# A change to a kernel

A Trainium2 kernel in raw Bass. Each change is traced through the code before it is run; then its result is given, and at the end why.

## The inputs

From the reference program:

~~~python
kernel_name = 'mk_perceiver_d1_seqx_r2_9a9650'
~~~

The reference program's inputs, by name, type and shape:

~~~text
x: float32 [16, 64, 512]
ctx_768: float32 [16, 1601, 384]
L0_xattn_ln1_g: float32 [512]
L0_xattn_ln1_b: float32 [512]
L0_xattn_ln2_g: float32 [384]
L0_xattn_ln2_b: float32 [384]
L0_xattn_Wq: float32 [512, 512]
L0_xattn_bq: float32 [512]
L0_xattn_Wk: float32 [384, 512]
L0_xattn_bk: float32 [512]
L0_xattn_Wv: float32 [384, 512]
L0_xattn_bv: float32 [512]
L0_xattn_Wo: float32 [512, 512]
L0_xattn_bo: float32 [512]
L0_attn_Wq: float32 [512, 512]
L0_attn_bq: float32 [512]
L0_attn_Wk: float32 [512, 512]
L0_attn_bk: float32 [512]
L0_attn_Wv: float32 [512, 512]
L0_attn_bv: float32 [512]
L0_attn_Wo: float32 [512, 512]
L0_attn_bo: float32 [512]
L0_attn_rel_emb: float32 [1023, 32]
L0_ffn_W1: float32 [2048, 512]
L0_ffn_b1: float32 [2048]
L0_ffn_W2: float32 [512, 2048]
L0_ffn_b2: float32 [512]
~~~

## The kernel

This version passes the check below. Parts that the changes do not touch are left out, as marked.

~~~python
from contextlib import ExitStack
import concourse.bass as bass
from concourse import mybir
F32 = mybir.dt.float32
F16 = mybir.dt.float16
BF16 = mybir.dt.bfloat16
ALU = mybir.AluOpType
ACT = mybir.ActivationFunctionType
AX = mybir.AxisListType
P = 128
def build_program(nc, A, out, dump=None):
    B, L, D = A["x"].shape
    _, S, DC = A["ctx_768"].shape
    E = A["L0_xattn_Wq"].shape[1]
    ROWS = B * L
    NT = ROWS // P
    KD, KC, KE = D // P, DC // P, E // P
    FT = S // P
    TAIL = S - FT * P
    NJ = FT + 1
# ... lines 21 to 24 left out
    SCALE = float(E) ** -0.5
    EPS = 1e-5
    ctx = ExitStack()
    with ctx:
        def sb(name, shape, dt=F32, stack=ctx):
            return stack.enter_context(nc.sbuf_tensor(name, shape, dt))
        def sem(name):
            return ctx.enter_context(nc.semaphore(name))
        bank = [ctx.enter_context(nc.psum_tensor(f"bank{i}", [P, 512], F32)) for i in range(2)]
        scores_ps = [ctx.enter_context(nc.psum_tensor(f"scores_ps{i}", [P, 1024], F32)) for i in range(2)]
        u_ps = ctx.enter_context(nc.psum_tensor("u_ps", [P, 512], F32))
        max_ps = ctx.enter_context(nc.psum_tensor("max_ps", [P, 512], F32))
        ones_f = sb("ones_f", [P, P])
        ident_f = sb("ident_f", [P, P])
# ... lines 39 to 41 left out
        x_sb = sb("x_sb", [P, NT, D])
        VEC = {}
        rows = 0
        for key, n in (("xattn_ln1_g", KD), ("xattn_ln1_b", KD), ("xattn_bq", KE), ("xattn_bk", KE),
                       ("xattn_ln2_g", KC), ("xattn_ln2_b", KC), ("xattn_bv", KE), ("attn_bq", KD),
                       ("attn_bk", KD), ("ffn_b1", A["L0_ffn_b1"].shape[0] // P)):
            VEC[key] = (rows, n)
            rows += n
        NVEC = rows
        vec_rows = sb("vec_rows", [NVEC, P])
        vec = sb("vec", [P, NVEC])
        vec_s = sb("vec_s", [P, NVEC])
        def cols(key, c):
            return vec_s[:, VEC[key][0] + c:VEC[key][0] + c + 1]
        def col(key, c):
            return vec[:, VEC[key][0] + c:VEC[key][0] + c + 1]
# ... lines 58 to 66 stand in the diff
        AREA = 172 * 1024
        area = sb("area", [P, AREA // 4])
        def carve(at, shape, dt=F32):
            size = 1
            for n in shape[1:]:
                size *= n
            size *= mybir.dt.size(dt)
            assert at % 4 == 0 and at + size <= AREA, (at, size)
            v = area[0:shape[0], at // 4:(at + size + 3) // 4]
            v = v if dt == F32 else v.bitcast(dt)
            if len(shape) > 2:
                letters = "abcde"[:len(shape) - 1]
                v = v.rearrange(f"p ({' '.join(letters)}) -> p {' '.join(letters)}", **{l: n for l, n in zip(letters[1:], shape[2:])})
            return v, at + (size + 3) // 4 * 4
        at = 0
# ... lines 82 to 89 stand in the diff
        DENSE_SMALL = at
        a_f, at = carve(at, [P, KC + 1, 512])
        ln_st = sb("ln_st", [P, NT, 6])
        ln_mv = sb("ln_mv", [P, NT, 2])
        ln_ve = sb("ln_ve", [P, NT])
        ln_r = sb("ln_r", [P, NT])
# ... lines 96 to 100 left out
        NPART = 3
        a_all, at = carve(at, [P, B, NPART * KC + 1, L], BF16)
        raw = pair([P, NJ, DC])
# ... lines 104 to 115 stand in the diff
        ve = pair([P, NJ])
# ... lines 117 to 123 stand in the diff
        mxa, at = carve(at, [P, L])
        mxb, at = carve(at, [P, L])
        mx, at = carve(at, [P, P])
        mq, at = carve(at, [L, 1])
        mbc, at = carve(at, [P, L])
        rz, at = carve(at, [P, L])
        F = A["L0_ffn_b1"].shape[0]
        KF = F // P
        H = D // A["L0_attn_rel_emb"].shape[1]
        DH = D // H
        HC = P // DH
        HP = H // 2
        REL = 2 * L
        MAXP = (A["L0_attn_rel_emb"].shape[0] + 1) // 2
        at = 0
        awq, at = carve(at, [P, KD, D])
        awk, at = carve(at, [P, KD, D])
        awv, at = carve(at, [P, KD, D])
        awo, at = carve(at, [P, KD, D])
        assert at <= DENSE_KEPT
        at = DENSE_SMALL
        w1T, at = carve(at, [P, KD, F], F16)
        w2T, at = carve(at, [P, KF, D], F16)
        rel_rows, at = carve(at, [REL, HC, DH])
        relbd, at = carve(at, [P, HC, REL])
        xbo, at = carve(at, [P, D])
        abo, at = carve(at, [P, D])
        fb2, at = carve(at, [P, D])
        abv, at = carve(at, [P, HP * DH])
        small, at = carve(at, [P, 64])
        BUF = at
        wraw, at = carve(at, [P, 4 * F])
        wneg, at = carve(at, [P, 4 * F], F16)
        wter, at = carve(at, [P, 4 * F], F16)
        at = BUF
        c2T, at = carve(at, [P, KC, P])
        yn, at = carve(at, [P, D])
        yT, at = carve(at, [P, KD, P])
        q2T, at = carve(at, [P, KD, P])
        kbd, at = carve(at, [P, KD, 2, HC, L])
        vbd, at = carve(at, [P, HP, 2, 2, DH])
        gs, at = carve(at, [P, H, REL])
        rsk, at = carve(at, [P, H, L])
        ssb, at = carve(at, [P, H, L])
        psb, at = carve(at, [P, H, L])
        ptT, at = carve(at, [P, HP, P])
        ctxT, at = carve(at, [P, KD, P])
        zn, at = carve(at, [P, D])
        zh, at = carve(at, [P, KD, P], F16)
        zl, at = carve(at, [P, KD, P], F16)
        gf, at = carve(at, [P, KF, P])
        gh, at = carve(at, [P, KF, P], F16)
        gl, at = carve(at, [P, KF, P], F16)
        xb2, at = carve(at, [P, D])
        ot, at = carve(at, [P, D])
        xc, at = carve(at, [P, D])
        zc, at = carve(at, [P, D])
# ... lines 181 to 184 left out
        ksc = sb("ksc", [P, KD])
        rows16, _ = carve(at, [P, 6, H]); at = _
        skew = nc.dram_tensor("skew", (P, H * REL), F32, kind="Internal").ap()
# ... lines 188 to 194 stand in the diff
            sub_done exp_done ph_ready pl_ready pv_done rz_ready c_ready out_stored
            dense_loaded rows_loaded w_loaded zeros_done rel_ps rel_step ab_step sum_ps ternary_step turned_w_ps turned_w
            c2_ready o_ps o_taken yT_ps yT_taken q2_ps q2_taken k2_ps k2_taken v2_ps v2_taken
            g_ps g_taken g_stored r_loaded s_ps s_step clip_done radd_done rowmax_done rowsub_done rowexp_done rowsum_done
            inv_step pn_done pt_ps pt_taken ctx_ps ctx_taken ao_ps ao_taken zT_ps zh_taken zT_taken f_ps gelu_done
            gh_ready gl_ready0 gl_ready1 out_ps out_ready x1_step st1 ag1 va1 rs1 y_ready st2 ag2 va2 rs2 z_ready xb_ready
# ... lines 201 to 211 stand in the diff
        OUT_S = OUT_WQT + KE
# ... lines 213 to 225 stand in the diff
            return (k, 0) if u == 1 else (k - 1, 1)
        def after(k, u):
            return (k, 1) if u == 0 else (k + 1, 0)
        def turned(u, j):
            return bank[(u + j) % 2][:, 0:KC * P].bitcast(F16).rearrange("p (h c k) -> p h c k", h=2, c=KC)
# ... lines 231 to 234 left out
        def at_least(eng, semaphore, value):
            if not (isinstance(value, int) and value <= 0):
                eng.wait_ge(semaphore, value)
        def wait_alone(eng, semaphore, value):
            eng.wait_ge(s["ident_ready"], 1)
# ... lines 240 to 245 left out
        def run_dense(eng, step):
            step(0, True, False, False)
            step(1, True, True, False)
            step(2, True, True, True)
            with eng.Fori(3, NT) as t:
                step(t, True, True, True)
            step(NT, False, True, True)
            step(NT + 1, False, False, True)
# ... lines 254 to 265 stand in the diff
                js = [j for j in GROUPS[g] if j < FT]
                sp.dma_start(raw[u][:, js[0]:js[-1] + 1, :], full[:, js[0]:js[-1] + 1, :]).then_inc(raw_loaded[u][g], 16)
                if g == NG - 1:
                    tail = ctx_in[n, FT * P:S, :] if isinstance(n, int) else ctx_in[bass.ds(n, 1), FT * P:S, :].squeeze(0)
# ... lines 270 to 275 stand in the diff
            for g in range(NG):
                load_group(1, 1, g)
            def load_a(n, u):
                sp.dma_start(acur[u][:, :, :], a_all[:, n, :, :] if isinstance(n, int) else
                             a_all[:, bass.ds(n, 1), :, :].squeeze(1)).then_inc(acur_loaded[u], 16)
# ... lines 281 to 294 stand in the diff
            first_rel = MAXP - 1 - L
            for h in range(HC):
                sp.dma_start(rel_rows[:, h, :], A["L0_attn_rel_emb"][first_rel:first_rel + REL, :]).then_inc(s["rows_loaded"], 16)
            for dst, key in ((xbo, "xattn_bo"), (abo, "attn_bo"), (fb2, "ffn_b2")):
                sp.dma_start(dst, A["L0_" + key].partition_broadcast(P)).then_inc(s["rows_loaded"], 16)
            bv = A["L0_attn_bv"].rearrange("(hp two d) -> two hp d", two=2, d=DH)
            for v in range(2):
                sp.dma_start(abv[v * L:(v + 1) * L, :].rearrange("p (hp d) -> p hp d", d=DH), bv[v].partition_broadcast(L)).then_inc(s["rows_loaded"], 16)
            sp.dma_start(wraw[:, :].rearrange("p (c e) -> p c e", c=KF), A["L0_ffn_W1"].rearrange("(c p) e -> p c e", p=P)).then_inc(s["w_loaded"], 16)
            sp.wait_ge(s["ternary_step"], 5)
            sp.dma_start(wraw[:, :].rearrange("p (c e) -> p c e", c=KD), A["L0_ffn_W2"].rearrange("(c p) e -> p c e", p=P)).then_inc(s["w_loaded"], 16)
            def skew_store(t):
                at_least(sp, s["radd_done"], t)
                sp.wait_ge(s["g_taken"], KD * (t + 1))
                sp.dma_start(skew, gs.rearrange("p h r -> p (h r)")).then_inc(s["g_stored"], 16)
            def skew_load(t):
                sp.wait_ge(s["g_stored"], 16 * (t + 1))
                for v in range(2):
                    src = bass.AP(tensor=skew.tensor, offset=v * L * H * REL + L - 1, ap=[[H * REL - 1, L], [REL, H], [1, L]])
                    sp.dma_start(rsk[v * L:(v + 1) * L, :, :], src).then_inc(s["r_loaded"], 16)
# ... lines 315 to 326 left out
        def _(pool):
# ... lines 328 to 341 left out
            def rstd(k, u, g):
# ... lines 343 to 348 left out
                pool.tensor_tensor(nb[u][:, sl], nb[u][:, sl], rs[u][:, sl], ALU.mult).then_inc(s["nb_ready"], 1)
            def low_part(k, u, j):
# ... lines 351 to 353 left out
                pool.tensor_tensor(xl[u][0:m, j, :], raw[u][0:m, j, :], xh[u][0:m, j, :], ALU.subtract).then_inc(s["lo_ready"], 1)
            def p_low(k, u):
                n = 2 * k + u
                pool.wait_ge(s["ph_ready"], n + 1)
                pool.tensor_tensor(pl[u][:, :, :], pf[u][:, :, :], ph[u][:, :, :], ALU.subtract).then_inc(s["pl_ready"], 1)
            def step(k, u, first=False, last=False):
                for j in range(NJ):
                    low_part(k, u, j)
                    if j == 1:
                        rstd(k, u, 1)
                    if j == 5:
                        rstd(k, u, 2)
                    if j == 9 and not last:
                        rstd(*after(k, u), 0)
                    if j == 10 and not first:
# ... lines 369 to 375 stand in the diff
                step(k, 1)
            step(B // 2 - 1, 0)
            step(B // 2 - 1, 1, last=True)
            p_low(B // 2 - 1, 1)
            def pw(a, b, t, var, done):
                pool.wait_ge(s[var], t + 1)
                pool.tensor_tensor(sm(b), sm(a), minus_half[:, 0:1], ALU.pow).then_inc(s[done], 1)
            pool.affine_select(out=anti_f[:, :], in_=ones_f[:, :], compare_op=ALU.is_equal, fill=0.0, base=-(P - 1),
                               pattern=[[1, P]], channel_multiplier=1).then_inc(s["rel_step"], 1)
            pool.wait_ge(s["c_ready"], B)
            pool.wait_ge(s["rows_loaded"], 16 * (HC + 5))
            pool.tensor_tensor(xbo, xbo, xvo_bias, ALU.add).then_inc(s["xb_ready"], 1)
            pool.wait_ge(s["xb_ready"], 1)
            for t in range(NT):
                pool.tensor_tensor(x_sb[:, t, :], x_sb[:, t, :], xbo, ALU.add).then_inc(s["xb_ready"], 1)
            def dense(t, c1, c2, c3):
                if c1:
                    pw(VE1, RS1, t, "va1", "rs1")
                if c2:
# ... lines 395 to 397 left out
                    pool.tensor_tensor(xb2, zc, fb2, ALU.add).then_inc(s["xb2_ready"], 1)
            run_dense(pool, dense)
        @block.scalar
        def _(act):
            act.wait_ge(s["ident_ready"], 1)
            act.copy(ident_h[:, :], ident_f[:, :]).then_inc(s["ident_ready"], 1)
            act.copy(ones_h[:, :], ones_f[:, :]).then_inc(s["ident_ready"], 1)
# ... lines 405 to 464 stand in the diff
                act.wait_ge(s["nb_ready"], NG * n + GROUP_OF[j] + 1)
                act.activation(raw[u][0:m, j, :], raw[u][0:m, j, :], ACT.Identity, bias=nb[u][0:m, j:j + 1],
                               scale=rs[u][0:m, j:j + 1]).then_inc(s["xn_done"], 1)
            def high_part(k, u, j):
# ... lines 469 to 472 left out
                act.copy(xh[u][0:m, j, :], raw[u][0:m, j, :]).then_inc(s["hi_ready"], 1)
            def exps(k, u):
                n = 2 * k + u
                act.wait_ge(s["sub_done"], n + 1)
                act.activation(pf[u][:, :, :], pf[u][:, :, :], ACT.Exp, bias=0.0, scale=1.0).then_inc(s["exp_done"], 1)
            def p_high(k, u):
# ... lines 479 to 487 stand in the diff
                        exps(*before(k, u))
# ... lines 489 to 496 stand in the diff
            step(B // 2 - 1, 0)
            step(B // 2 - 1, 1)
            exps(B // 2 - 1, 1)
            p_high(B // 2 - 1, 1)
            def gelus(t, half):
                for f4 in range(2 * half, 2 * half + 2):
# ... lines 503 to 505 left out
                    for f in range(4):
                        act.activation(gf[:, 4 * f4 + f, :], FBANK[f4][:, f * P:(f + 1) * P], ACT.Gelu, bias=col("ffn_b1", 4 * f4 + f),
                                       scale=1.0).then_inc(s["gelu_done"], 1)
            def row_exp(t):
                act.wait_ge(s["rowsub_done"], t + 1)
                act.activation(psb, ssb, ACT.Exp, bias=0.0, scale=1.0).then_inc(s["rowexp_done"], 1)
# ... lines 512 to 516 left out
            def yT_out(t):
# ... lines 518 to 520 left out
            def qk_out(t):
# ... lines 522 to 525 left out
                for m in range(KD):
                    for h in range(HC):
                        act.activation(kbd[h * DH:(h + 1) * DH, m, :, h, :],
                                       ww[h * DH:(h + 1) * DH, m * P:(m + 1) * P].rearrange("p (b j) -> p b j", b=2), ACT.Identity,
                                       bias=ksc[h * DH:(h + 1) * DH, m:m + 1], scale=DH ** -0.5).then_inc(s["k2_taken"], 1)
# ... lines 531 to 558 left out
        def _(pe):
            pe.wait_ge(s["ident_ready"], 3)
            pe.wait_ge(s["vec_loaded"], 16 * len(VEC))
            pe.transpose(max_ps[:, 0:NVEC], vec_rows[:, :], ident_f[0:NVEC, 0:NVEC]).then_inc(s["vec_T"], 1)
            pe.wait_ge(s["wk_loaded"], 16)
            for e in range(KE):
                for c in range(KC):
                    ins = pe.transpose(tb[e][:, c * P:(c + 1) * P], wk[:, c, e * P:(e + 1) * P], ident_f[:, :])
                ins.then_inc(s["prep_ps"], 1)
            pe.wait_ge(s["wq_loaded"], 16)
            for e in range(KE):
                pe.wait_ge(s["prep_out"], e + 1)
                for c in range(KD):
                    ins = pe.transpose(tb[e][:, c * P:(c + 1) * P], wq[:, c, e * P:(e + 1) * P], ident_f[:, :])
                ins.then_inc(s["prep_ps"], 1)
            pe.wait_ge(s["vec_ready"], 2)
            for n, (w, vec_key, kk) in enumerate(((wk, "xattn_ln2_b", KC), (wq, "xattn_ln1_b", KD))):
                for e in range(KE):
                    for c in range(kk):
# ... lines 578 to 599 stand in the diff
                    pe.wait_ge(s["ln_done"], NT + t + 1)
                    at_least(pe, s["yT_out"], t - 2)
# ... lines 602 to 644 stand in the diff
                at_least(pe, s["evac_done"], NJ * n + j - 1)
                tp = turned(u, j)
                for h, src in enumerate((xh, xl)):
                    for c in range(KC):
                        ins = pe.transpose(tp[:, h, c, 0:m], src[u][0:m, j, c * P:(c + 1) * P], ident_h[0:m, 0:m])
                ins.then_inc(s["tp_ready"], 1)
            def scores(k, u, j):
                n, m = 2 * k + u, P if j < FT else TAIL
# ... lines 653 to 658 stand in the diff
                    w = min(BANKT, NJ - j)
                    o = scores_ps[u][:, j * L:(j + w) * L].rearrange("p (t q) -> p t q", t=w)
                    pe.matmul(o, sel_b[:, :], acur[u][:, NPART * KC, :].unsqueeze(1).to_broadcast([P, w, L]),
# ... lines 662 to 670 left out
            def turn_max(k, u):
                pe.wait_ge(s["max_all"], 2 * k + u + 1)
                pe.transpose(max_ps[:, 0:P], mx[:, :], ident_f[:, :]).then_inc(s["maxT_ready"], 1)
# ... lines 674 to 677 left out
            def products(k, u, js):
# ... lines 679 to 682 left out
                for j in js:
# ... lines 684 to 689 left out
                    for b in (ph, pl):
                        ins = pe.matmul(u_ps[:, KC * L:(KC + 1) * L], ones_h[0:m, :], b[u][0:m, j, :], start=False,
                                        stop=(j == NJ - 1 and b is pl), skip_group_check=True)
# ... lines 693 to 698 stand in the diff
                    elif done:
                        scores(*before(k, u), NJ - 1)
                    if done:
                        if j == 1:
                            turn_max(*before(k, u))
                        if j == 2:
# ... lines 705 to 710 stand in the diff
                step(k, 0)
                step(k, 1)
            step(B // 2 - 1, 0)
            step(B // 2 - 1, 1)
            scores(B // 2 - 1, 1, NJ - 1)
# ... lines 716 to 719 left out
            pe.wait_ge(s["c_ready"], B)
# ... lines 721 to 724 left out
            pe.transpose(ws[0:1, 256:384], sm(BMAX), ident_f[:, :]).then_inc(s["rel_ps"], 1)
# ... lines 726 to 873 left out
        def _(dve):
# ... lines 875 to 886 left out
            def variances(k, u, g):
# ... lines 888 to 890 left out
                dve.tensor_scalar(nb[u][:, sl], mv[u][:, sl, 0], -1.0, None, ALU.mult).then_inc(s["negmu_ready"], 1)
                dve.tensor_scalar(ve[u][:, sl], mv[u][:, sl, 1], EPS, None, ALU.add).then_inc(s["var_ready"], 1)
# ... lines 893 to 898 left out
            dve.wait_ge(s["vec_T"], 1)
            dve.tensor_copy(vec[:, :], max_ps[:, 0:NVEC]).then_inc(s["vec_ready"], 1)
            dve.tensor_scalar(vec_s[:, :], max_ps[:, 0:NVEC], SCALE, None, ALU.mult).then_inc(s["vec_ready"], 1)
# ... lines 902 to 904 left out
            def row_stats(i, h):
                src = (x_sb, y)[i]
# ... lines 907 to 913 stand in the diff
                for t in half:
                    dve.wait_ge(s["ln_stat"], NT * i + t + 1)
                    dve.bn_aggr(ln_mv[:, t, :], ln_st[:, t, :]).then_inc(s["ln_aggr"], 1)
                dve.wait_ge(s["ln_aggr"], NT * i + half[-1] + 1)
                dve.tensor_scalar(ln_ve[:, half[0]:half[-1] + 1], ln_mv[:, half[0]:half[-1] + 1, 1], EPS, None, ALU.add).then_inc(s["ln_var"], 1)
            def row_norm(i, h):
                src = (x_sb, y)[i]
                dve.wait_ge(s["ln_rstd"], 2 * i + h + 1)
                for t in range(NT // 2 * h, NT // 2 * (h + 1)):
                    dve.tensor_scalar(y[:, t, :], src[:, t, :], ln_mv[:, t, 0:1], ln_r[:, t:t + 1], ALU.subtract,
                                      ALU.mult).then_inc(s["ln_done"], 1)
# ... lines 925 to 929 left out
            row_stats(1, 1)
# ... lines 931 to 955 stand in the diff
                    dve.wait_ge(s["bn_done"], NJ * (2 * ahead[0] + ahead[1]) + ahead[2] + 1)
                dve.wait_ge(s["tp_ready"], NJ * n + j + 1)
                at_least(dve, s["score_done"], NJ * n + j - 1)
# ... lines 959 to 988 left out
            def context(k, u):
# ... lines 990 to 993 left out
                dve.tensor_tensor(cT[:, :, bass.ds(n * L, L)], u_ps[:, 0:KC * L].rearrange("p (c q) -> p c q", q=L),
                                  rz[:, :].unsqueeze(1).to_broadcast([P, KC, L]), ALU.mult).then_inc(s["c_ready"], 1)
            def step(k, u, done=2, last=False):
                for j in range(NJ):
                    ahead = (k, u, NJ - 1) if j == 0 else None if last else (*after(k, u), j - 1)
                    if ahead:
                        stats(*ahead)
                    if done and j == 1:
                        max_rest(*before(k, u))
                    evacuate(k, u, j, ahead)
                    if ahead:
                        gather(*ahead)
                    if done:
                        if j == 1:
                            max_of_query(*before(k, u))
                        if j == 3:
                            copy_max(*before(k, u))
                            subtract_max(*before(k, u))
                    if j == 8 and done == 2:
# ... lines 1013 to 1020 stand in the diff
                step(k, 1)
            step(B // 2 - 1, 0)
            step(B // 2 - 1, 1, last=True)
            K = B // 2 - 1
# ... lines 1025 to 1035 left out
            dve.wait_ge(s["c_ready"], B)
            dve.wait_ge(s["pl_ready"], B)
            dve.tensor_reduce(sm(BMAX), vec[:, VEC["ffn_b1"][0]:VEC["ffn_b1"][0] + KF], AX.X, ALU.max, apply_absolute_value=True).then_inc(s["ab_step"], 1)
# ... lines 1039 to 1052 left out
            for w in range(2):
# ... lines 1054 to 1071 left out
                for o in range(nout):
                    for c8 in range(0, nin, 8 if nin > 4 else 4):
                        n8 = min(8, nin)
                        dve.wait_ge(s["turned_w_ps"], GW * w + i + 1)
                        dst = w1T[:, o, c8 * P:(c8 + n8) * P] if w == 0 else w2T[:, o, :]
# ... lines 1077 to 1081 left out
            def c2(t):
                at_least(dve, s["o_ps"], t)
                src = cT[:, :, t * P:(t + 1) * P] if isinstance(t, int) else cT[:, :, bass.ds(t * P, P)]
# ... lines 1085 to 1199 left out
~~~

## The check

Each version is built for the chip and then run in the instruction-level simulator with its race detector on. The run must end, and the outputs must be finite and agree with the reference within bounds. A version can fail by a data race, a semaphore race, a deadlock, NaN or inf, wrong values, a read of memory that it has not written, or a refusal by the build. The simulator fills memory that was never written with NaN and refuses most reads of bytes that still belong to an earlier tile.

## Change 1, to the kernel above

~~~diff
--- before.py
+++ after.py
@@ -58,9 +58,7 @@
         yT_all = sb("yT_all", [P, KD, ROWS])
         cT = yT_all[:, 0:KC, :]
         sel_b = sb("sel_b", [P, P], BF16)
-        s_vec = sb("s_vec", [P, KE])
         t_vec = sb("t_vec", [P, KE])
-        r_vec = sb("r_vec", [P, KD])
         u_const = sb("u_const", [P, KC])
         c_const = sb("c_const", [P, 1])
         sv_vec = sb("sv_vec", [P, KE])
@@ -82,8 +80,11 @@
         wq, at = carve(at, [P, KD, E])
         wk, at = carve(at, [P, KC, E])
         wqT, at = carve(at, [P, KE, D])
-        wkT, at = carve(at, [P, KE, DC])
-        wqk, at = carve(at, [P, KD, DC])
+        wkT, at = carve(at, [P, KE, DC + 1])
+        wqk, at = carve(at, [P, KD, DC + 1])
+        xwo, _ = carve(0, [P, KE, D])
+        xwv, _ = carve(KD * E * 4, [P, KC, E])
+        wvT, _ = carve((KD + KC) * E * 4, [P, KE, DC])
         DENSE_KEPT = at
         xwvo, at = carve(at, [P, KC, D])
         xvo_bias, at = carve(at, [P, D])
@@ -104,12 +105,8 @@
         y, _ = carve(at - NJ * DC * 4, [P, NT, D])
         xh, xl = [None, None], [None, None]
         for i in range(2):
-            xv_at = at
             xh[i], at = carve(at, [P, NJ, DC], F16)
             xl[i], at = carve(at, [P, NJ, DC], F16)
-        xwv, xv_at = carve(xv_at, [P, KC, E])
-        xwo, xv_at = carve(xv_at, [P, KE, D])
-        assert xv_at <= at
         xT = pair([P, 2, KC, P], F16)
         st = pair([P, NJ, 6])
         mv = pair([P, NJ, 2])
@@ -117,7 +114,6 @@
         rs = pair([P, NJ])
         nb = pair([P, NJ])
         acur = pair([P, NPART * KC + 1, L], BF16)
-        wvT, _ = carve(at, [P, KE, DC])
         pf = pair([P, NJ, L])
         ph = pair([P, NJ, L], F16)
         pl = pair([P, NJ, L], F16)
@@ -188,7 +184,7 @@
         anti_f = sb("anti_f", [P, P])
         ws, wr, ww = bank[0], bank[1], max_ps
         gbank = [scores_ps[1][:, 0:512], scores_ps[1][:, 512:1024]]
-        names = """consts_ready ident_ready vec_loaded vec_T vec_ready x_loaded wq_loaded wk_loaded
+        names = """consts_ready ident_ready vec_loaded vec_T vec_ready wq_loaded wk_loaded
             ln_stat ln_aggr ln_var ln_rstd ln_done xT_ready yT_out prep_ps prep_out uc_ready a_fp32 a_part
             xvo_loaded wo_ps wo_out sel_ready raw_tail_zero bn_done aggr_done var_ready negmu_ready rstd_ready nb_ready xn_done hi_ready lo_ready
             tp_ready evac_done score_done max_a max_b max_tail max_all maxT_ready maxq_ready maxbc_ready maxbc_copied
@@ -201,11 +197,11 @@
             xb2_ready stored ab2_step""".split()
         s = {n: sem(n) for n in names}
         raw_loaded = [[sem(f"raw_loaded{u}{g}") for g in range(NG)] for u in range(2)]
+        x_loaded = [sem(f"x_loaded{h}") for h in range(2)]
         acur_loaded = [sem(f"acur_loaded{u}") for u in range(2)]
         ctx_in = A["ctx_768"]
         NAF = NPART * (KC + 1)
         tb = [scores_ps[0][:, 0:512], scores_ps[0][:, 512:1024], scores_ps[1][:, 0:512], scores_ps[1][:, 512:1024]]
-        ub = [tb, [bank[0], bank[1], max_ps, u_ps]]
         xb3 = [bank[0], bank[1], max_ps]
         OUT_WKT = KE
         OUT_WQT = OUT_WKT + KE
@@ -213,13 +209,13 @@
         OUT_T = OUT_S + KE
         OUT_QK = OUT_T + KD
         OUT_UC = OUT_QK + 1
-        OUT_R = OUT_UC + KD
-        OUT_C = OUT_R + 1
+        OUT_C = OUT_UC + 1
         WO_S = KE
         WO_VT = WO_S + KE
         WO_VO = WO_VT + KC
-        WO_B = WO_VO + 1
-        WOP = 1 + KE + KC + 1
+        FOLD_PIECES = KC + 1
+        PIECES = FOLD_PIECES + 1 + KE + KC + 1
+        piece_bank = [tb[2], tb[3], u_ps]
         FBANK = [wr, ww, wr, ww]
         GW = 2 * KD
         def before(k, u):
@@ -254,12 +250,12 @@
         block = ctx.enter_context(nc.Block())
         @block.sync
         def _(sp):
-            for t in range(NT):
-                sp.dma_start(x_sb[:, t, :], A["x"].rearrange("b l d -> (b l) d")[t * P:(t + 1) * P, :]).then_inc(s["x_loaded"], 16)
+            sp.dma_start(wk[:, :, :], A["L0_xattn_Wk"].rearrange("(c p) e -> p c e", p=P)).then_inc(s["wk_loaded"], 16)
+            sp.dma_start(wq[:, :, :], A["L0_xattn_Wq"].rearrange("(c p) e -> p c e", p=P)).then_inc(s["wq_loaded"], 16)
             for key, (r, n) in VEC.items():
                 sp.dma_start(vec_rows[r:r + n, :], A["L0_" + key].rearrange("(c p) -> c p", p=P)).then_inc(s["vec_loaded"], 16)
-            sp.dma_start(wk[:, :, :], A["L0_xattn_Wk"].rearrange("(c p) e -> p c e", p=P)).then_inc(s["wk_loaded"], 16)
-            sp.dma_start(wq[:, :, :], A["L0_xattn_Wq"].rearrange("(c p) e -> p c e", p=P)).then_inc(s["wq_loaded"], 16)
+            for t in range(NT):
+                sp.dma_start(x_sb[:, t, :], A["x"].rearrange("b l d -> (b l) d")[t * P:(t + 1) * P, :]).then_inc(x_loaded[t // (NT // 2)], 16)
             def load_group(n, u, g):
                 full = ctx_in[n, 0:FT * P, :] if isinstance(n, int) else ctx_in[bass.ds(n, 1), 0:FT * P, :].squeeze(0)
                 full = full.rearrange("(p j) d -> p j d", j=FT)
@@ -270,6 +266,7 @@
                     sp.dma_start(raw[u][0:TAIL, FT, :], tail).then_inc(raw_loaded[u][g], 16)
             for g in range(NG):
                 load_group(0, 0, g)
+            sp.wait_ge(s["prep_ps"], 2 * KE + KD + 4)
             sp.dma_start(xwv, A["L0_xattn_Wv"].rearrange("(c p) e -> p c e", p=P)).then_inc(s["xvo_loaded"], 16)
             sp.dma_start(xwo, A["L0_xattn_Wo"].rearrange("(c p) e -> p c e", p=P)).then_inc(s["xvo_loaded"], 16)
             sp.wait_ge(s["xT_ready"], NT)
@@ -281,14 +278,17 @@
             sp.wait_ge(s["a_part"], NAF)
             load_a(0, 0)
             load_a(1, 1)
-            sp.wait_ge(s["a_part"], 2 * NAF)
-            with sp.Fori(0, B // 2 - 1) as k:
+            def load_next(k):
                 for u in range(2):
                     for g in range(NG):
                         wait_alone(sp, s["lo_ready"], NJ * 2 * k + NJ * u + GROUPS[g][-1] + 1)
                         load_group(2 * k + 2 + u, u, g)
                     wait_alone(sp, s["score_done"], NJ * 2 * k + NJ * (u + 1))
                     load_a(2 * k + 2 + u, u)
+            load_next(0)
+            sp.wait_ge(s["a_part"], 2 * NAF)
+            with sp.Fori(1, B // 2 - 1) as k:
+                load_next(k)
             sp.wait_ge(s["c_ready"], B)
             for dst, key in ((awq, "attn_Wq"), (awk, "attn_Wk"), (awv, "attn_Wv"), (awo, "attn_Wo")):
                 sp.dma_start(dst, A["L0_" + key].rearrange("(c p) e -> p c e", p=P)).then_inc(s["dense_loaded"], 16)
@@ -369,7 +369,6 @@
                         p_low(*before(k, u))
             rstd(0, 0, 0)
             step(0, 0, first=True)
-            pool.wait_ge(s["wo_ps"], WOP)
             step(0, 1)
             with pool.Fori(1, B // 2 - 1) as k:
                 step(k, 0)
@@ -405,60 +404,53 @@
             act.wait_ge(s["vec_ready"], 2)
             for e in range(KE):
                 act.wait_ge(s["prep_ps"], e + 1)
-                act.copy(wkT[:, e, :], tb[e][:, 0:DC]).then_inc(s["prep_out"], 1)
+                act.copy(wkT[:, e, 0:DC], tb[e][:, 0:DC]).then_inc(s["prep_out"], 1)
             for e in range(KE):
                 act.wait_ge(s["prep_ps"], KE + e + 1)
                 act.copy(wqT[:, e, :], tb[e]).then_inc(s["prep_out"], 1)
             act.wait_ge(s["prep_ps"], 2 * KE + 2)
             for e in range(KE):
-                act.activation(s_vec[:, e:e + 1], u_ps[:, e:e + 1], ACT.Identity, bias=col("xattn_bk", e), scale=1.0).then_inc(s["prep_out"], 1)
+                act.activation(wkT[:, e, DC:DC + 1], u_ps[:, e:e + 1], ACT.Identity, bias=col("xattn_bk", e), scale=1.0).then_inc(s["prep_out"], 1)
             act.wait_ge(s["prep_ps"], 2 * KE + 2)
             for e in range(KE):
                 act.activation(t_vec[:, e:e + 1], u_ps[:, KE + e:KE + e + 1], ACT.Identity, bias=col("xattn_bq", e), scale=1.0).then_inc(s["prep_out"], 1)
             for c in range(KD):
                 act.wait_ge(s["prep_ps"], 2 * KE + 3 + c)
-                act.activation(wqk[:, c, :], tb[c][:, 0:DC], ACT.Identity, bias=0.0, scale=col("xattn_ln1_g", c)).then_inc(s["prep_out"], 1)
-            act.wait_ge(s["prep_ps"], 2 * KE + KD + 5)
+                act.activation(wqk[:, c, :], tb[c][:, 0:DC + 1], ACT.Identity, bias=0.0, scale=col("xattn_ln1_g", c)).then_inc(s["prep_out"], 1)
+            act.wait_ge(s["prep_ps"], 2 * KE + KD + 4)
             act.copy(u_const[:, :], u_ps[:, 8:8 + KC]).then_inc(s["prep_out"], 1)
-            act.wait_ge(s["prep_ps"], 2 * KE + KD + 4)
-            for c in range(KD):
-                act.activation(r_vec[:, c:c + 1], u_ps[:, 12 + c:13 + c], ACT.Identity, bias=0.0, scale=col("xattn_ln1_g", c)).then_inc(s["prep_out"], 1)
-            act.wait_ge(s["prep_ps"], 2 * KE + KD + 5)
             act.copy(c_const[:, :], u_ps[:, 16:17]).then_inc(s["prep_out"], 1)
             def rows_out(h):
                 for t in range(NT // 2 * h, NT // 2 * (h + 1)):
                     act.wait_ge(s["xT_ready"], t + 1)
                     act.copy(yT_all[:, :, t * P:(t + 1) * P], xb3[t % 3][:, :].rearrange("p (c r) -> p c r", c=KD)).then_inc(s["yT_out"], 1)
-            def parts_out(h):
+            def parts_out(h, part):
                 HB = 512 // L
-                for part in range(NPART):
-                    for c in range(KC + 1):
-                        i = (KC + 1) * part + c
-                        act.wait_ge(s["a_fp32"], NAF * h + i + 1)
-                        if c < KC:
-                            dst = a_all[:, h * HB:(h + 1) * HB, KC * part + c, :]
-                            act.copy(dst, a_f[:, c, :].rearrange("p (b l) -> p b l", l=L)).then_inc(s["a_part"], 1)
-                        else:
-                            r = slice((0, 64, 96)[part], P)
-                            act.copy(a_all[r, h * HB:(h + 1) * HB, NPART * KC, :],
-                                     a_f[r, c, :].rearrange("p (b l) -> p b l", l=L)).then_inc(s["a_part"], 1)
-            def xvo_out():
-                act.wait_ge(s["wo_ps"], 1)
-                for e in range(KE):
-                    act.activation(sv_vec[:, e:e + 1], tb[3][:, e:e + 1], ACT.Identity, bias=col("xattn_bv", e), scale=1.0).then_inc(s["wo_out"], 1)
-                for e in range(KE):
-                    act.wait_ge(s["wo_ps"], e + 2)
-                    act.copy(wvT[:, e, :], tb[e][:, P:P + DC]).then_inc(s["wo_out"], 1)
-                for m in range(KC):
-                    act.wait_ge(s["wo_ps"], KE + m + 2)
-                    act.activation(xwvo[:, m, :], tb[m], ACT.Identity, bias=0.0, scale=col("xattn_ln2_g", m)).then_inc(s["wo_out"], 1)
-                act.wait_ge(s["wo_ps"], WOP)
-                act.copy(xvo_bias, tb[3]).then_inc(s["wo_out"], 1)
+                for c in range(KC + 1):
+                    act.wait_ge(s["a_fp32"], NAF * h + (KC + 1) * part + c + 1)
+                    if c < KC:
+                        dst = a_all[:, h * HB:(h + 1) * HB, KC * part + c, :]
+                        act.copy(dst, a_f[:, c, :].rearrange("p (b l) -> p b l", l=L)).then_inc(s["a_part"], 1)
+                    else:
+                        r = slice((0, 64, 96)[part], P)
+                        act.copy(a_all[r, h * HB:(h + 1) * HB, NPART * KC, :],
+                                 a_f[r, c, :].rearrange("p (b l) -> p b l", l=L)).then_inc(s["a_part"], 1)
+            def piece_out(i):
+                src = piece_bank[i % 3]
+                i -= FOLD_PIECES
+                act.wait_ge(s["wo_ps"], i + 1)
+                if i == 0:
+                    for e in range(KE):
+                        act.activation(sv_vec[:, e:e + 1], src[:, e:e + 1], ACT.Identity, bias=col("xattn_bv", e), scale=1.0).then_inc(s["wo_out"], 1)
+                elif i <= KE:
+                    act.copy(wvT[:, i - 1, :], src[:, 0:DC]).then_inc(s["wo_out"], 1)
+                elif i <= KE + KC:
+                    act.activation(xwvo[:, i - KE - 1, :], src[:, :], ACT.Identity, bias=0.0,
+                                   scale=col("xattn_ln2_g", i - KE - 1)).then_inc(s["wo_out"], 1)
+                else:
+                    act.copy(xvo_bias, src[:, :]).then_inc(s["wo_out"], 1)
             rows_out(0)
             rows_out(1)
-            parts_out(0)
-            parts_out(1)
-            xvo_out()
             def norm(k, u, j):
                 n = 2 * k + u
                 m = P if j < FT else TAIL
@@ -479,9 +471,19 @@
                 n = 2 * k + u
                 act.wait_ge(s["exp_done"], n + 1)
                 act.copy(ph[u][:, :, :], pf[u][:, :, :]).then_inc(s["ph_ready"], 1)
-            def step(k, u, first=False):
+            def step(k, u, first=False, extra=None):
                 for j in range(NJ):
                     norm(k, u, j)
+                    if extra == 0:
+                        if j in (3, 4, 5):
+                            parts_out(0, j - 3)
+                        if j - 3 >= FOLD_PIECES:
+                            piece_out(j - 3)
+                    if extra == 1:
+                        if j < 3:
+                            piece_out(NJ + j - 3)
+                        if j in (3, 6, 9):
+                            parts_out(1, j // 3 - 1)
                     if j >= 1:
                         high_part(k, u, j - 1)
                     if j == 8 and not first:
@@ -489,8 +491,8 @@
                     if j == 9 and not first:
                         p_high(*before(k, u))
                 high_part(k, u, NJ - 1)
-            step(0, 0, first=True)
-            step(0, 1)
+            step(0, 0, first=True, extra=0)
+            step(0, 1, extra=1)
             with act.Fori(1, B // 2 - 1) as k:
                 step(k, 0)
                 step(k, 1)
@@ -578,22 +580,18 @@
                         ins = pe.matmul(u_ps[:, KE * n + e:KE * n + e + 1], w[:, c, e * P:(e + 1) * P], col(vec_key, c),
                                         start=(c == 0), stop=(c == kk - 1))
                 ins.then_inc(s["prep_ps"], 1)
-            pe.wait_ge(s["prep_out"], OUT_WQT)
+            pe.wait_ge(s["prep_out"], OUT_S)
             for c in range(KD):
                 for e in range(KE):
-                    ins = pe.matmul(tb[c][:, 0:DC], wqT[:, e, c * P:(c + 1) * P], wkT[:, e, :], start=(e == 0), stop=(e == KE - 1))
+                    ins = pe.matmul(tb[c][:, 0:DC + 1], wqT[:, e, c * P:(c + 1) * P], wkT[:, e, :], start=(e == 0), stop=(e == KE - 1))
                 ins.then_inc(s["prep_ps"], 1)
             pe.wait_ge(s["prep_out"], OUT_T)
             for m in range(KC):
                 for e in range(KE):
                     ins = pe.matmul(u_ps[:, 8 + m:9 + m], wkT[:, e, m * P:(m + 1) * P], t_vec[:, e:e + 1], start=(e == 0), stop=(e == KE - 1))
             ins.then_inc(s["prep_ps"], 1)
-            for c in range(KD):
-                for e in range(KE):
-                    ins = pe.matmul(u_ps[:, 12 + c:13 + c], wqT[:, e, c * P:(c + 1) * P], s_vec[:, e:e + 1], start=(e == 0), stop=(e == KE - 1))
-            ins.then_inc(s["prep_ps"], 1)
             for e in range(KE):
-                ins = pe.matmul(u_ps[:, 16:17], t_vec[:, e:e + 1].to_broadcast([P, P]), s_vec[:, e:e + 1], start=(e == 0), stop=(e == KE - 1))
+                ins = pe.matmul(u_ps[:, 16:17], t_vec[:, e:e + 1].to_broadcast([P, P]), wkT[:, e, DC:DC + 1], start=(e == 0), stop=(e == KE - 1))
             ins.then_inc(s["prep_ps"], 1)
             def turn_rows(h):
                 for t in range(NT // 2 * h, NT // 2 * (h + 1)):
@@ -602,43 +600,47 @@
                     for c in range(KD):
                         ins = pe.transpose(xb3[t % 3][:, c * P:(c + 1) * P], y[:, t, c * P:(c + 1) * P], ident_f[:, :])
                     ins.then_inc(s["xT_ready"], 1)
-            def fold(h):
-                pe.wait_ge(s["yT_out"], NT // 2 * (h + 1))
-                pe.wait_ge(s["prep_out"], OUT_C)
-                rhs = [yT_all[:, c, h * 512:(h + 1) * 512] for c in range(KD)]
-                for m in range(KC):
-                    for c in range(KD):
-                        ins = pe.matmul(ub[h][m][:, :], wqk[:, c, m * P:(m + 1) * P], rhs[c], start=(c == 0), stop=(c == KD - 1))
-                    ins.then_inc(s["uc_ready"], 1)
+            def fold(h, m, dst):
+                if m == 0:
+                    pe.wait_ge(s["yT_out"], NT // 2 * (h + 1))
+                    pe.wait_ge(s["prep_out"], OUT_C)
                 for c in range(KD):
-                    ins = pe.matmul(ub[h][KC][:, :], r_vec[:, c:c + 1].to_broadcast([P, P]), rhs[c], start=(c == 0), stop=(c == KD - 1))
+                    w = wqk[:, c, m * P:(m + 1) * P] if m < KC else wqk[:, c, DC:DC + 1].to_broadcast([P, P])
+                    ins = pe.matmul(dst[:, :], w, yT_all[:, c, h * 512:(h + 1) * 512], start=(c == 0), stop=(c == KD - 1))
                 ins.then_inc(s["uc_ready"], 1)
+            def piece(i):
+                dst = piece_bank[i % 3]
+                if i < 2:
+                    pe.wait_ge(s["a_fp32"], KC + 1)
+                elif 3 <= i < 3 + FOLD_PIECES:
+                    pe.wait_ge(s["a_fp32"], NAF + i - 2)
+                elif i >= 3 + FOLD_PIECES:
+                    pe.wait_ge(s["wo_out"], KE + i - 3 - FOLD_PIECES)
+                if i < FOLD_PIECES:
+                    fold(1, i, dst)
+                    return
+                i -= FOLD_PIECES
+                if i == 0:
+                    pe.wait_ge(s["xvo_loaded"], 32)
+                    for e in range(KE):
+                        for c in range(KC):
+                            ins = pe.matmul(dst[:, e:e + 1], xwv[:, c, e * P:(e + 1) * P], col("xattn_ln2_b", c), start=(c == 0), stop=(c == KC - 1))
+                elif i <= KE:
+                    for c in range(KC):
+                        ins = pe.transpose(dst[:, c * P:(c + 1) * P], xwv[:, c, (i - 1) * P:i * P], ident_f[:, :])
+                elif i <= KE + KC:
+                    m = i - KE - 1
+                    pe.wait_ge(s["wo_out"], WO_VT)
+                    for e in range(KE):
+                        ins = pe.matmul(dst[:, :], wvT[:, e, m * P:(m + 1) * P], xwo[:, e, :], start=(e == 0), stop=(e == KE - 1))
+                else:
+                    for e in range(KE):
+                        ins = pe.matmul(dst[:, :], sv_vec[:, e:e + 1].to_broadcast([P, P]), xwo[:, e, :], start=(e == 0), stop=(e == KE - 1))
+                ins.then_inc(s["wo_ps"], 1)
             turn_rows(0)
-            fold(0)
+            for m in range(KC + 1):
+                fold(0, m, tb[m])
             turn_rows(1)
-            fold(1)
-            pe.wait_ge(s["xvo_loaded"], 32)
-            pe.wait_ge(s["a_fp32"], KC + 1)
-            for e in range(KE):
-                for c in range(KC):
-                    ins = pe.matmul(tb[3][:, e:e + 1], xwv[:, c, e * P:(e + 1) * P], col("xattn_ln2_b", c), start=(c == 0), stop=(c == KC - 1))
-            ins.then_inc(s["wo_ps"], 1)
-            for e in range(KE):
-                if e == KE - 1:
-                    pe.wait_ge(s["wo_out"], WO_S)
-                for c in range(KC):
-                    ins = pe.transpose(tb[e][:, (c + 1) * P:(c + 2) * P], xwv[:, c, e * P:(e + 1) * P], ident_f[:, :])
-                ins.then_inc(s["wo_ps"], 1)
-            pe.wait_ge(s["wo_out"], WO_VT)
-            for m in range(KC):
-                for e in range(KE):
-                    ins = pe.matmul(tb[m], wvT[:, e, m * P:(m + 1) * P], xwo[:, e, :], start=(e == 0), stop=(e == KE - 1))
-                ins.then_inc(s["wo_ps"], 1)
-            for e in range(KE):
-                ins = pe.matmul(tb[3], sv_vec[:, e:e + 1].to_broadcast([P, P]), xwo[:, e, :], start=(e == 0), stop=(e == KE - 1))
-            ins.then_inc(s["wo_ps"], 1)
-            pe.wait_ge(s["a_fp32"], NAF + KC + 1)
-            pe.wait_ge(s["wo_out"], WO_B)
             def turn(k, u, j):
                 n, m = 2 * k + u, P if j < FT else TAIL
                 pe.wait_ge(s["lo_ready"], NJ * n + j + 1)
@@ -653,6 +655,9 @@
                 if j == 0:
                     if isinstance(n, int) and n == 0:
                         pe.wait_ge(s["sel_ready"], 4)
+                        pe.wait_ge(s["a_fp32"], KC + 1)
+                    if isinstance(n, int) and n == 1:
+                        pe.wait_ge(s["wo_out"], WO_VO + 1)
                     at_least(pe, s["sub_done"], n - 1)
                     pe.wait_ge(acur_loaded[u], 16 * (k + 1))
                 if j % BANKT == 0:
@@ -693,6 +698,8 @@
                     ins.then_inc(s["pv_done"], 1)
             def step(k, u, done=2):
                 for j in range(NJ):
+                    if isinstance(k, int) and k == 0 and u == 0 and j == 0:
+                        pe.wait_ge(s["yT_out"], NT)
                     turn(k, u, j)
                     if j >= 1:
                         scores(k, u, j - 1)
@@ -705,6 +712,8 @@
                             spread_max(*before(k, u))
                     if j in PV_AT and PV_AT[j][0] <= done:
                         products(*back(k, u, PV_AT[j][0]), PV_AT[j][1])
+                    if not done:
+                        piece(j)
             step(0, 0, done=0)
             step(0, 1, done=1)
             with pe.Fori(1, B // 2 - 1) as k:
@@ -907,7 +916,7 @@
                 half = range(NT // 2 * h, NT // 2 * (h + 1))
                 for t in half:
                     if i == 0:
-                        dve.wait_ge(s["x_loaded"], 16 * (t + 1))
+                        dve.wait_ge(x_loaded[h], 16 * (NT // 2))
                     else:
                         dve.wait_ge(s["ln_done"], t + 1)
                     dve.bn_stats(ln_st[:, t, :], src[:, t, :]).then_inc(s["ln_stat"], 1)
@@ -931,25 +940,26 @@
             row_norm(1, 0)
             row_norm(1, 1)
             early_stats()
-            def parts(h):
+            def weights(h, c, src):
+                dve.wait_ge(s["uc_ready"], (KC + 1) * h + c + 1)
+                at_least(dve, s["a_part"], NAF * h)
+                if c < KC:
+                    ins = dve.tensor_scalar(a_f[:, c, :], src[:, :], u_const[:, c:c + 1], cols("xattn_ln2_g", c), ALU.add, ALU.mult)
+                else:
+                    ins = dve.tensor_scalar(a_f[:, c, :], src[:, :], c_const[:, :], SCALE, ALU.add, ALU.mult)
+                ins.then_inc(s["a_fp32"], 1)
+            def leave(h, part):
                 HB = 512 // L
                 for c in range(KC + 1):
-                    dve.wait_ge(s["uc_ready"], (KC + 1) * h + c + 1)
-                    at_least(dve, s["a_part"], NAF * h)
-                    if c < KC:
-                        ins = dve.tensor_scalar(a_f[:, c, :], ub[h][c][:, :], u_const[:, c:c + 1], cols("xattn_ln2_g", c), ALU.add, ALU.mult)
-                    else:
-                        ins = dve.tensor_scalar(a_f[:, c, :], ub[h][c][:, :], c_const[:, :], SCALE, ALU.add, ALU.mult)
-                    ins.then_inc(s["a_fp32"], 1)
-                for part in range(1, NPART):
-                    for c in range(KC + 1):
-                        dve.wait_ge(s["a_part"], NAF * h + (KC + 1) * (part - 1) + c + 1)
-                        r = slice(0, P) if c < KC else slice((0, 64, 96)[part], P)
-                        f = a_f[r, c, :].rearrange("p (b l) -> p b l", l=L)
-                        dve.tensor_tensor(f, f, a_all[r, h * HB:(h + 1) * HB, KC * (part - 1) + c if c < KC else NPART * KC, :],
-                                          ALU.subtract).then_inc(s["a_fp32"], 1)
-            parts(0)
-            parts(1)
+                    dve.wait_ge(s["a_part"], NAF * h + (KC + 1) * (part - 1) + c + 1)
+                    r = slice(0, P) if c < KC else slice((0, 64, 96)[part], P)
+                    f = a_f[r, c, :].rearrange("p (b l) -> p b l", l=L)
+                    dve.tensor_tensor(f, f, a_all[r, h * HB:(h + 1) * HB, KC * (part - 1) + c if c < KC else NPART * KC, :],
+                                      ALU.subtract).then_inc(s["a_fp32"], 1)
+            for c in range(KC + 1):
+                weights(0, c, tb[c])
+            for part in range(1, NPART):
+                leave(0, part)
             def evacuate(k, u, j, ahead):
                 n, m = 2 * k + u, P if j < FT else TAIL + 1
                 if ahead:
@@ -1013,8 +1023,11 @@
                         context(*back(k, u, 2))
                     if j == 9:
                         max_first(k, u)
+                    if done == 0 and 1 <= j <= FOLD_PIECES:
+                        weights(1, j - 1, piece_bank[(j - 1) % 3])
+                    if done == 1 and j in (3, 6):
+                        leave(1, j // 3)
             step(0, 0, done=0)
-            dve.wait_ge(s["wo_ps"], WOP)
             step(0, 1, done=1)
             with dve.Fori(1, B // 2 - 1) as k:
                 step(k, 0)
~~~

### Trace

**Step 1. Hunks in order.**
- SBUF vectors: `s_vec` and `r_vec` go.
- Area: `wkT` and `wqk` widen to DC+1. `xwo`, `xwv` and `wvT` become overlays at byte 0, KD·E·4 and (KD+KC)·E·4. Their old overlays on `xh[1]/xl[1]` and after `acur` go.
- Names: `x_loaded` becomes two semaphores. `ub`, `OUT_R`, `WO_B` and `WOP` go; `FOLD_PIECES`, `PIECES` and `piece_bank` come.
- sync: weights load before x, a `prep_ps` wait stands before the xvo loads, and `load_next(0)` is peeled.
- pool: the `WOP` wait goes.
- scalar: the s column goes into `wkT`; `parts_out` and `piece_out` move inside steps (0,0) and (0,1).
- tensor: the r fold becomes a column of `wqk`; `fold(1)` and the Wv/Wo work become `piece(j)` in step (0,0); new waits in `scores` and `step`.
- vector: the x wait; `parts` is split into `weights` and `leave`; the `WOP` wait goes.

**Step 2. Sizes.** The `two`/`L` views with 128 partitions give L=64. Two halves of 512 rows give B=16, NT=8. `tb[e][:, P:P+DC]` in one bank and four `ub` banks give KC=3, DC=384. KD=KE=4. Then FOLD_PIECES=4 and PIECES=4+1+4+3+1=13, NAF=12. `piece(j)` and `piece_out(NJ + j - 3)` pair exactly when NJ=13, which fits `scores_ps` (13·64 ≤ 1024), so 13 is used.

**Step 3. Do the overlays collide?** wq takes 0–8192, wk to 14336, wqT to 22528, wkT (4·385·4=6160) to 28688, wqk to 34848. `xwo` covers wq exactly, `xwv` covers wk, and `wvT` (6144 B) lies inside wqT. Readers of wq and wk are the transposes and the u_ps matmuls, all at or before `prep_ps` 10. SP waits `2 * KE + KD + 4` = 16, later than all of them. wqT's last reader is the wqk product (`prep_ps` 14), and wvT is written only after a later `wo_ps`.

Area total: DENSE_SMALL 43040, a_f to 51232, a_all to 71712, raw to 111648, xh/xl to 151584, xT to 154656, statistics to 155800, acur to 158360, pf/ph/pl to 171672, mxa through rz to 173212. The limit is 176128. The printed carves leave 2916 B and the growth is only 32 B, so space holds. `DENSE_KEPT` ≥ 32768 still holds.

**Step 4. Prep counts.** PE: 4+4+2+4+1+1 = 16, agreeing with ACT's final wait. ACT: 4+4+4+4+4+1+1 = 22, and OUT_C = 20+1+1 = 22. Is the s column ready for the 385-column product? ACT writes `wkT[:, e, DC:DC+1]` as increments 9–12, and PE waits `OUT_S`=12. The output is 1540 B, inside a bank. Does PE write u_ps while ACT reads t? PE waits `OUT_T` first. u_const and c_const are read after 16, when PE is finished with u_ps. r = Wq·s times ln1_g is the same as before, because `wqk` is scaled by `ln1_g` over all 385 columns.

**Step 5. x semaphores.** Four DMAs each add 16 to `x_loaded[h]`; the wait is 64. Only the full sum passes; the Trainium skill's DMA page warns that two DMAs in flight that share a semaphore can fill a smaller count.

**Step 6. Piece banks.** The rotation is tb[2], tb[3], u_ps.
- Pieces 0 and 1 wait `a_fp32`≥4: `weights(0,2)` and `weights(0,3)` have read those banks. Piece 2 uses u_ps, last read by c_const before OUT_C.
- Piece 3 waits 13 = `weights(1,0)`, the reader of piece 0. Pieces 4, 5, 6 wait 14, 15, 16, the readers of pieces 1, 2, 3.
- Piece 7 waits `wo_out`≥4 (the four sv writes of piece 4); piece 8 waits 5, piece 9 waits 6, piece 12 waits 9, each the evacuation three earlier. Products also wait WO_VT=8, after all four wvT copies.

Every reuse has its reader awaited, so the bank collision that the PSUM page of the Trainium skill warns of does not arise. Image 0's `scores` writes tb[0], tb[1] after `a_fp32`≥4. Image 1's `scores` waits `WO_VO + 1` = 12, the total of 4+4+3+1, before touching tb[2], tb[3]. Could attention products hit u_ps before piece 11 leaves it? They need image 0's exponentials, whose maximum is turned at j=1 after that same wait.

**Step 7. Does step (0,0) deadlock?** ACT at j=3 runs `parts_out(0,0)`, needing `a_fp32` 1–4 from vector code that depends only on `fold(0)`. `leave(0,1)` needs that; j=4 and j=5 follow alike. Do norm(0..5) need vector's step? Group 2's rstd comes after low_part(5), which needs norm(6) already, so group 2 starts at 7 or later; groups 0 and 1 have statistics ahead from `early_stats`, whose body is left out. So `a_part` reaches 12, `load_a` runs, and PE's scores(0,0,0) proceeds.

Vector at j=1 needs `uc_ready` 5 from piece 0 (PE j=0); at j=4 it needs piece 3, which waits 13 from vector j=1. ACT j=7 takes piece 4, and PE trip 4 needs only hi_ready 5 from ACT trip 5. Tightest: PE trip 9 waits `wo_out` 8, given at ACT trip 11; trip 11 needs piece 8, and PE trip 8 needs high_part(8) at ACT trip 9. Piece 12 needs 9 from ACT trip 12, which needs only piece 9. No cycle.

**Step 8. Step (0,1).** ACT trips 0–2 drain pieces 10–12, all issued in PE step (0,0). PE trip 1 waits 12, from ACT trip 2, which needs rstd(0,1,0) from pool trip 9 of the step before. Vector trip 3 `leave(1,1)` needs ACT trip 3. ACT trip 6 needs vector trip 3, whose evacuate needs high_part(3) at ACT trip 4. ACT trip 9 needs vector trip 6, which needs ACT trip 7. It advances. Vector's look-ahead wants image 2: `load_next(0)` issues it before the wait for 24, so SP does not stall it.

**Step 9. a_f, a_all and SP.** `weights(1,c)` waits `a_part`≥12, so ACT has finished reading a_f. `load_a` of images 0–3 reads half 0 only (8 images), complete at 12; `parts_out(1,·)` writes images 8–15. Images from 4 on come after 24. `load_next(0)` passes ints; `load_group` and `load_a` branch on `isinstance(n, int)`. The body of `wait_alone` is left out after its first line.

**Step 10. Removed waits.** Pool's `WOP` guarded xl[1] and vector's guarded pf; both overlays have moved. PE's new `yT_out`≥8 guards bank[0] and bank[1] before `turn`. xvo_bias reaches pool through `wo_out` 12, PE's scores and `c_ready`. `context` writes cT over yT_all only after products, which follow `fold(1)` on PE.

**Step 11. Weighing.** No fault was found. The riskiest new access is the piece rotation through tb[2], tb[3] and u_ps beside running attention; `pe.wait_ge(s["wo_out"], WO_VO + 1)` with the per-piece waits closes it. What remains open is the left-out helper bodies. The forecast is a pass.

Verdict before the run: it passes the check (chance of passing: 86 in 100).

### Result

The version passed the check.

## Why change 1 passed

A near version failed with a semaphore race:

~~~text
SemaphoreRace: DVE (I-6075) waits for semaphore $105 x_loaded >= 16, which can be met by SP (I-64) (incremented it to 16) and also by SP (I-71) (incremented it to 128): on hardware the wait may pass after either.
~~~

From that version to this one:

~~~diff
--- before.py
+++ after.py
@@ -185,5 +185,5 @@
         ws, wr, ww = bank[0], bank[1], max_ps
         gbank = [scores_ps[1][:, 0:512], scores_ps[1][:, 512:1024]]
-        names = """consts_ready ident_ready vec_loaded vec_T vec_ready x_loaded wq_loaded wk_loaded
+        names = """consts_ready ident_ready vec_loaded vec_T vec_ready wq_loaded wk_loaded
             ln_stat ln_aggr ln_var ln_rstd ln_done xT_ready yT_out prep_ps prep_out uc_ready a_fp32 a_part
             xvo_loaded wo_ps wo_out sel_ready raw_tail_zero bn_done aggr_done var_ready negmu_ready rstd_ready nb_ready xn_done hi_ready lo_ready
@@ -198,4 +198,5 @@
         s = {n: sem(n) for n in names}
         raw_loaded = [[sem(f"raw_loaded{u}{g}") for g in range(NG)] for u in range(2)]
+        x_loaded = [sem(f"x_loaded{h}") for h in range(2)]
         acur_loaded = [sem(f"acur_loaded{u}") for u in range(2)]
         ctx_in = A["ctx_768"]
@@ -255,5 +256,5 @@
                 sp.dma_start(vec_rows[r:r + n, :], A["L0_" + key].rearrange("(c p) -> c p", p=P)).then_inc(s["vec_loaded"], 16)
             for t in range(NT):
-                sp.dma_start(x_sb[:, t, :], A["x"].rearrange("b l d -> (b l) d")[t * P:(t + 1) * P, :]).then_inc(s["x_loaded"], 16)
+                sp.dma_start(x_sb[:, t, :], A["x"].rearrange("b l d -> (b l) d")[t * P:(t + 1) * P, :]).then_inc(x_loaded[t // (NT // 2)], 16)
             def load_group(n, u, g):
                 full = ctx_in[n, 0:FT * P, :] if isinstance(n, int) else ctx_in[bass.ds(n, 1), 0:FT * P, :].squeeze(0)
@@ -278,6 +279,5 @@
             load_a(0, 0)
             load_a(1, 1)
-            sp.wait_ge(s["a_part"], 2 * NAF)
-            with sp.Fori(0, B // 2 - 1) as k:
+            def load_next(k):
                 for u in range(2):
                     for g in range(NG):
@@ -286,4 +286,8 @@
                     wait_alone(sp, s["score_done"], NJ * 2 * k + NJ * (u + 1))
                     load_a(2 * k + 2 + u, u)
+            load_next(0)
+            sp.wait_ge(s["a_part"], 2 * NAF)
+            with sp.Fori(1, B // 2 - 1) as k:
+                load_next(k)
             sp.wait_ge(s["c_ready"], B)
             for dst, key in ((awq, "attn_Wq"), (awk, "attn_Wk"), (awv, "attn_Wv"), (awo, "attn_Wo")):
@@ -913,5 +917,5 @@
                 for t in half:
                     if i == 0:
-                        dve.wait_ge(s["x_loaded"], 16 * (t + 1))
+                        dve.wait_ge(x_loaded[h], 16 * (NT // 2))
                     else:
                         dve.wait_ge(s["ln_done"], t + 1)
~~~

The place most exposed was the arrival of x. `SP` now issues the weights and vectors first, then eight x loads. The near version had all eight add 16 to one `x_loaded`, while `DVE` waited for `16 * (t + 1)`. The message shows the first wait, for 16, met by I-64 (to 16) or by I-71 (to 128).

The rule comes from the message and from the Trainium skill's DMA page: a partial sum of transfers that share a semaphore and are not ordered among themselves or by the wait does not say whose data has landed. Here `x_loaded[t // (NT // 2)]` gives each half four loads, and `dve.wait_ge(x_loaded[h], 16 * (NT // 2))` waits for 64, which only all four can supply.

The shared form also stands in the passing kernel. There x was issued before the vectors, and `dve.wait_ge(s["vec_T"], 1)` precedes the statistics, so the checker likely counted x complete by then. That protection is not shown for a chip.

The near diff also moves `load_next(0)` ahead of `sp.wait_ge(s["a_part"], 2 * NAF)`. Otherwise vector's look-ahead to image 2 in step (0,1) likely precedes the `leave` calls that `a_part` 24 needs, which would be a deadlock. That was not run separately.

The trace in hindsight. The forecast was right. Step 5 decided it: four loads of 16 make the awaited 64. Step 8 also caught that `load_next(0)` precedes the wait for 24.

Step 7 has a false statement: "PE trip 4 needs only hi_ready 5". `turn` waits on `lo_ready`, here 5, and on `evac_done` 3; piece 4 further waits for `a_fp32` 14 and `xvo_loaded` 32. None of these needs `ACT` trip 7, so its conclusion stands.

Step 2 inferred NJ=13, step 7 relied on the unprinted `early_stats`, step 8 on the unprinted `stats`, and step 9 on the rest of `wait_alone`. NJ=13 follows from the printed `NJ = FT + 1` and the shape of `ctx_768`; the pass settles the other doubts for the simulator only.

To carry over, when loads are reordered on a queue, recheck every wait on a semaphore that several of them share: unless the waiting engine already knows the loads complete by an earlier wait, or the loads that the wait does not count are ordered after the wait or after the loads that it counts, wait for the full sum of its loads, or give each separately awaited group its own semaphore.
